# A change to a kernel

A Trainium2 kernel in raw Bass. Each change is traced through the code before it is run; then its result is given, and at the end why.

## The inputs

From the reference program:

~~~python
kernel_name = 'mk_macaron_d2_jaxref_r8_3be298'
~~~

The reference program's inputs, by name, type and shape:

~~~text
L0_attn_x: float32 [1, 1024, 256]
L0_attn_Wq: float32 [256, 256]
L0_attn_bq: float32 [256]
L0_attn_Wk: float32 [256, 256]
L0_attn_bk: float32 [256]
L0_attn_Wv: float32 [256, 256]
L0_attn_bv: float32 [256]
L0_attn_Wo: float32 [256, 256]
L0_attn_bo: float32 [256]
L0_ffn_w1: float32 [1024, 256]
L0_ffn_b1: float32 [1024]
L0_ffn_w2: float32 [256, 1024]
L0_ffn_b2: float32 [256]
L1_attn_in_proj_weight: float32 [1024, 256]
L1_attn_conv1d_weight: float32 [512, 4]
L1_attn_x_proj_weight: float32 [160, 512]
L1_attn_dt_proj_weight: float32 [512, 128]
L1_attn_dt_proj_bias: float32 [512]
L1_attn_A_log: float32 [512, 16]
L1_attn_D: float32 [512]
L1_attn_out_proj_weight: float32 [256, 512]
L1_ffn_centroids: float32 [16, 256]
L1_ffn_gate_bias: float32 [16]
L1_ffn_wg_s: float32 [256, 256]
L1_ffn_wu_s: float32 [256, 256]
L1_ffn_wd_s: float32 [256, 256]
L1_ffn_wg: float32 [16, 256, 128]
L1_ffn_wu: float32 [16, 256, 128]
L1_ffn_wd: float32 [16, 128, 256]
~~~

## The kernel

This version passes the check below. Parts that the changes do not touch are left out, as marked.

~~~python
from contextlib import ExitStack
import numpy as np
import concourse.bass as bass
from concourse import mybir
F = mybir.dt.float32
R = mybir.dt.float32r
BF = mybir.dt.bfloat16
U32 = mybir.dt.uint32
ALU = mybir.AluOpType
ACT = mybir.ActivationFunctionType
AX = mybir.AxisListType.X
P = 128
S = 1024
D = 256
NT = S // P
CH = 512
NCH = S // CH
TC = CH // P
FF = 1024
NH = 16
DI = 512
DN = 16
NE = 16
EPS = 1e-5
NB = (2 * S + NE * (P - 1)) // P
WB = 4
CONST = {}
# ... lines 28 to 32 left out
NCONST = _at
WSTAGE = {"qkv": 1536, "o": 512, "in": 2048, "xp": 768, "dt": 512, "outw": 1024, "cen": 32, "sh": 1536}
class Line:
    def __init__(self, engine, sem):
        self.e, self.sem, self.n, self.waited = engine, sem, 0, {}
    def wait(self, *tokens):
        for t in tokens:
            if t is None:
                continue
            if isinstance(t, list):
                self.wait(*t)
                continue
            key, sem, v = t
            if self.waited.get(key, 0) < v:
                self.waited[key] = v
                self.e.wait_ge(sem, v)
    def __call__(self, fn, *tokens, inc=True):
        self.wait(*tokens)
        if not inc:
            fn(self.e)
            return None
        self.n += 1
        fn(self.e).then_inc(self.sem, 1)
        return (self.sem.name, self.sem, self.n)
    @property
    def last(self):
        return (self.sem.name, self.sem, self.n) if self.n else None
class Slots:
    def __init__(self, items):
        self.free = [(i, []) for i in items]
    def get(self):
        return self.free.pop(0)
    def put(self, item, *tokens):
        self.free.append((item, list(tokens)))
class Area:
    def __init__(self, t, n):
        self.t, self.n, self.at = t, n, 0
    def take(self, n):
        a = self.at
        self.at += n
        assert self.at <= self.n, (self.at, self.n)
        return self.t[:, a:a + n]
def build(nc, d):
    ctx = ExitStack()
    with ctx:
        def sb(name, shape, dt):
            return ctx.enter_context(nc.sbuf_tensor(name, shape, dt))
        nsem = [0]
        def sem(name):
            nsem[0] += 1
            return ctx.enter_context(nc.semaphore(name))
        PS = ctx.enter_context(nc.psum_tensor("PS", [P, 8, 512], F))
        X = sb("X", [P, NT, D], F)
        C = sb("C", [P, NCONST], F)
# ... lines 87 to 89 left out
        XN = sb("XN", [P, 2, 2, NCH, CH], R)
        HOT = sb("HOT", [P, 32], R)
        TRI = sb("TRI", [P, 2 * P], BF)
        SM = sb("SM", [P, 320], F)
        early = ExitStack()
        NRA, NFA = 22528, 17792
        RA = early.enter_context(nc.sbuf_tensor("RA", [P, NRA], R))
        FA = early.enter_context(nc.sbuf_tensor("FA", [P, NFA], F))
        GX = nc.dram_tensor("GX", [NB * P, D], F, kind="Internal").ap()
        GY = nc.dram_tensor("GY", [NB * P, D], F, kind="Internal").ap()
# ... lines 100 to 105 left out
        def cst(name):
            a, n = CONST[name]
            return C[:, a:a + n]
        ident = cst("ident")
        identb, maskS, maskT = (BC16[:, i * P:(i + 1) * P] for i in range(3))
        class Chan:
            def __init__(self, name):
                self.sem, self.n = sem(name), 0
            def __call__(self, out, in_, *tokens):
                sp.wait(*tokens)
                self.n += 16
                nc.sync.dma_start(out, in_).then_inc(self.sem, 16)
                return (self.sem.name, self.sem, self.n)
        def everyone():
            return [x.last for x in lines]
        banks = Slots([PS[:, i, :] for i in range(8)])
        def mm(out, lhsT, rhs, start, stop, *tokens, inc=False, skip=False):
            return pe(lambda e: e.matmul(out, lhsT, rhs, start=start, stop=stop, skip_group_check=skip),
                      *tokens, inc=inc)
        def group(out, pairs, *tokens, start=True, stop=True, skip=False):
            t = None
            for i, (a, b) in enumerate(pairs):
                t = mm(out, a, b, start and i == 0, stop and i == len(pairs) - 1,
                       *(tokens if i == 0 else ()), inc=i == len(pairs) - 1, skip=skip)
            return t
        def three(a, b):
            return [(a[0], b[0]), (a[1], b[0]), (a[0], b[1])]
        def tr(out, in_, *tokens, inc=True):
            return pe(lambda e: e.matmul(out, in_, ident, start=True, stop=True, is_transpose=True),
                      *tokens, inc=inc)
        def split(hi, lo, src, *tokens, on=None):
            on = on or act
            if on is act:
                t1 = act(lambda e: e.activation(hi, src, ACT.Copy), *tokens)
            else:
                t1 = on(lambda e: e.tensor_copy(hi, src), *tokens)
            t2 = dve(lambda e: e.tensor_tensor(lo, src, hi.bitcast(F), ALU.subtract), t1, *tokens)
            return [t1, t2]
# ... lines 144 to 146 left out
        t_c16 = Chan("s_b16")(b16, d["b16"])
        t_tri = dve(lambda e: e.tensor_copy(TRI[:, :], b16[:, 384:640]), t_c16)
        t_c16 = dve(lambda e: e.tensor_copy(BC16[:, :], b16[:, 0:384]), t_c16)
# ... lines 150 to 183 left out
        t_eps = pool(lambda e: e.memset(mhalf, -0.5))
        def norm(ch, tmps, st, t_in, t_xnfree, pair=False):
            tk = []
            for i in range(TC):
# ... lines 188 to 200 left out
            for i in range(TC):
                t = ch * TC + i
                tmp, fr = tmps.get()
                n = dve(lambda e: e.tensor_scalar(tmp, X[:, t, :], st[:, 24 + 2 * i:25 + 2 * i], rs[:, i:i + 1],
                                                  ALU.subtract, ALU.mult), a, *fr)
                tr(b0[:, i * P:i * P + P], tmp[:, 0:P], n, t_c, *f0, inc=False)
                p = tr(b1[:, i * P:i * P + P], tmp[:, P:2 * P], *f1)
                tmps.put(tmp, p)
            out = []
            for k, b in ((0, b0), (1, b1)):
                tt = split(XN[:, 0, k, ch, :], XN[:, 1, k, ch, :], b, p, t_xnfree)
                if not pair:
                    banks.put(b, *tt)
                out += tt
            if pair:
                banks2.put(bp, *out)
            return out, n
        def xn(k, ch, a=0, b=CH):
            return (XN[:, 0, k, ch, a:b], XN[:, 1, k, ch, a:b])
        def ffn0(t_in):
            bar = everyone()
            ra, fa = Area(RA, NRA), Area(FA, NFA)
            H = [ra.take(8 * CH).rearrange("p (f n) -> p f n", f=8) for _ in range(2)]
            t_hfree = [None] * 8
            hs = Slots([fa.take(CH) for _ in range(4)])
            tmps = Slots([fa.take(D) for _ in range(4)])
            sts = [fa.take(40) for _ in range(NCH)]
            t_out = [None] * NT
            for ln in lines:
                ln.wait(bar)
            for ch in range(NCH):
# ... lines 232 to 234 left out
                xa = X[:, ch * TC:ch * TC + TC, :]
                t_b = pool(lambda e: e.tensor_tensor(xa, xa, b2h.unsqueeze(1).broadcast_to([P, TC, D]), ALU.add),
                           t_n, t_b2h)
                accs = [banks.get() for _ in range(TC)]
                t_h = []
                def down(f):
                    for i in range(TC):
                        acc, fr = accs[i]
                        t = group(acc[:, 0:D], [(Hh[:, f, i * P:i * P + P], W2Q[:, f, :]),
                                                (Hl[:, f, i * P:i * P + P], W2Q[:, f, :])],
                                  t_h[f], t_w2q, *(fr if f == 0 else ()), start=f == 0, stop=f == 7)
                        if f == 7:
                            accs[i] = (acc, t)
                    t_hfree[f] = t
                for f in range(8):
# ... lines 250 to 262 left out
                for i in range(TC):
                    acc, t = accs[i]
                    xt = X[:, ch * TC + i, :]
                    t = dve(lambda e: e.scalar_tensor_tensor(xt, acc[:, 0:D], 0.5, xt, ALU.mult, ALU.add), t, t_b)
                    banks.put(acc, t)
                    t_out[ch * TC + i] = t
            return t_out
        def stage_of():
            return [FA[:, NFA - 3072:NFA - 1536], FA[:, NFA - 1536:NFA]]
        wst = stage_of()
        ch_w = [Chan("s_wst0"), Chan("s_wst1")]
        def attention(t_in):
            bar = everyone()
            for ln in lines:
                ln.wait(bar)
            ra, fa = Area(RA, NRA), Area(FA, NFA - 3072)
            Wq = [ra.take(1536).rearrange("p (k n) -> p k n", k=2) for _ in range(2)]
            Wo = [ra.take(512).rearrange("p (k n) -> p k n", k=2) for _ in range(2)]
            KT = ra.take(8 * S).rearrange("p (j n) -> p j n", j=8)
            QT = ra.take(8 * CH).rearrange("p (j n) -> p j n", j=8)
            Qall = ra.take(TC * 1024)
            kk = ra.take(2048)
            Ks = Slots([kk[:, 0:1024], kk[:, 1024:2048]])
            V = fa.take(8 * 512).rearrange("p (t n) -> p t n", t=8)
            PT = Slots([fa.take(1024) for _ in range(8)])
            sets = Slots([])
            set0 = (fa.take(512), fa.take(512), fa.take(512))
            raw = fa.take(512)
            sts_ = [fa.take(40) for _ in range(NCH)]
            rc = fa.take(16)
            M = fa.take(16)
            att = wst[0][:, 0:1024].rearrange("p (t n) -> p t n", t=TC)
            w1_ = wst[1]
            set1 = (w1_[:, 0:512], w1_[:, 512:1024], w1_[:, 1024:1536])
            t = ch_w[0](wst[0], d["qkv"], bar)
            t_wq = split(Wq[0].rearrange("p k n -> p (k n)"), Wq[1].rearrange("p k n -> p (k n)"), wst[0], t, on=dve)
            t = ch_w[1](wst[1][:, 0:512], d["o"], bar)
            t_wo = split(Wo[0].rearrange("p k n -> p (k n)"), Wo[1].rearrange("p k n -> p (k n)"), wst[1][:, 0:512], t, on=dve)
            t_wst = [t_wq[1], t_wo[1]]
            sets.free = [(set0, []), (set1, list(t_wst))]
            t_attfree = list(t_wst)
            pads = []
            Qv = Qall.bitcast(F).rearrange("p (t h c) -> p (t h) c", t=TC, c=64)
            pads.append(pool(lambda e: e.memset(Qv[:, :, 32:48], 0.0)))
            kv = kk.bitcast(F).rearrange("p (t h c) -> p (t h) c", t=2, c=64)
            pads.append(pool(lambda e: e.memset(kv[:, :, 32:34], -1.0)))
            pads.append(pool(lambda e: e.memset(kv[:, :, 34:48], 0.0)))
            vv = V.rearrange("p t (h c) -> p (t h) c", c=32)
            pads.append(pool(lambda e: e.memset(vv[:, :, 16:17], 1.0)))
            pads.append(pool(lambda e: e.memset(vv[:, :, 17:32], 0.0)))
            t_out = [None] * NT
            Q4 = Qall.rearrange("p (t h c) -> p t h c", t=TC, c=64)
            shared = {"raw": None, "kt": [], "qfree": None, "att": t_attfree, "qt": [None] * 4}
            def project(ch):
                qkv0, f0_ = sets.get()
                tmps = Slots([qkv0[1][:, 0:256], qkv0[1][:, 256:512], qkv0[2][:, 0:256], qkv0[2][:, 256:512]])
                tmps.free = [(x, list(f0_)) for x, _ in tmps.free]
                t_xn, t_n = norm(ch, tmps, sts_[ch], t_in, None, pair=True)
                sets.put(qkv0, *[f for _, f in tmps.free])
                xa = X[:, ch * TC:ch * TC + TC, :]
                bo = cst("bo").unsqueeze(1).broadcast_to([P, TC, D])
                t_b = pool(lambda e: e.tensor_tensor(xa, xa, bo, ALU.add), t_n, t_c)
                if ch:
                    z_ = pool(lambda e: e.memset(Qv[:, :, 32:34], 0.0), shared["qfree"])
                else:
                    z_ = pads
                t_q = []
                yield
                for i in range(TC):
                    t = ch * TC + i
                    A = [xn(k, ch, i * P, i * P + P) for k in range(2)]
                    bk, fr = banks2.get()
                    m0 = group(bk[:, 0, :], [p for k in range(2) for p in three(A[k], [w[:, k, 0:512] for w in Wq])],
                               t_xn, t_wq, *fr)
                    m1 = group(bk[:, 1, 0:256], [p for k in range(2) for p in three(A[k], [w[:, k, 512:768] for w in Wq])])
                    yield
                    st, fs = sets.get()
                    qk, t1b, t2b = st
# ... lines 341 to 344 left out
                    r2 = dve(lambda e: e.tensor_tensor(vt, bk[:, 1, 0:256].rearrange("p (h c) -> p h c", c=16), bv, ALU.add),
                             m1, pads)
                    banks2.put(bk, r1, r2)
                    cs = cst("CC")[:, t * 16:t * 16 + 16].unsqueeze(1).broadcast_to([P, 32, 16])
                    q3 = qk.rearrange("p (h c) -> p h c", c=16)
                    o3 = t1b.rearrange("p (h c) -> p h c", c=16)
                    w3 = t2b.rearrange("p (h c) -> p h c", c=16)
                    se = cst("SS")[:, t * 16:t * 16 + 8].unsqueeze(1).broadcast_to([P, 32, 8])
                    so = cst("SS")[:, t * 16 + 8:t * 16 + 16].unsqueeze(1).broadcast_to([P, 32, 8])
                    a = pool(lambda e: e.tensor_tensor(o3, q3, cs, ALU.mult), r1, *fs)
                    b = dve(lambda e: e.tensor_tensor(w3[:, :, 0:8], q3[:, :, 8:16], se, ALU.mult), r1)
                    c = dve(lambda e: e.tensor_tensor(w3[:, :, 8:16], q3[:, :, 0:8], so, ALU.mult))
                    yield
                    r = dve(lambda e: e.tensor_tensor(qk, t1b, t2b, ALU.add), a, b, c)
                    rq = qk[:, 0:256].rearrange("p (h c) -> p h c", c=16)
# ... lines 360 to 370 left out
                    t_q.append([e1, e2, e3])
                    yield
                    bk, fr = banks2.get()
                    for jj in range(8):
                        p = tr(bk[:, jj // 4, (jj % 4) * P:(jj % 4) * P + P], ks[:, jj * P:jj * P + P].bitcast(F),
                               g1, g2, g3, *fr, inc=jj == 7)
                    Ks.put(ks, p)
                    dst = KT[:, :, t * P:t * P + P]
                    src = bk.rearrange("p b (j n) -> p (b j) n", n=P)
                    if i % 2:
                        tk = act(lambda e: e.activation(dst, src, ACT.Copy), p)
                    else:
                        tk = dve(lambda e: e.tensor_copy(dst, src), p)
                    banks2.put(bk, tk)
                    shared["kt"].append(tk)
                    yield
                shared["q", ch] = [t_q, z_]
                shared["b", ch] = t_b
            def turn(ch, g, toks, free, on):
                bk, fr = banks2.get()
                for b in range(2):
                    j = 2 * g + b
                    for i in range(TC):
                        p = tr(bk[:, b, i * P:i * P + P], Qall[:, i * 1024 + j * P:i * 1024 + j * P + P].bitcast(F),
                               toks, *fr, inc=b == 1 and i == TC - 1)
                dst = QT[:, 2 * g:2 * g + 2, :]
                if on is act:
                    tk = act(lambda e: e.activation(dst, bk, ACT.Copy), p, free)
                else:
                    tk = dve(lambda e: e.tensor_copy(dst, bk), p, free)
                banks2.put(bk, tk)
                return tk, p
            def maxima(ch, g):
                tq, _ = turn(ch, g, shared["q", ch], shared["qt"][g], dve)
                yield
                M3 = M.rearrange("p (t h) -> p t h", t=TC)
                Ms = M3
                kt_ = list(shared["kt"])
                t_m = shared.get("m")
                for i in range(TC):
                    w = (ch * TC + i + 1) * P
                    for hh in range(4):
                        j, o = 2 * g + hh // 2, 64 * (hh % 2)
                        bk, fr = banks2.get()
                        flat = bk.rearrange("p b n -> p (b n)")
                        for c0 in range(0, w, 512):
                            c1 = min(w, c0 + 512)
                            mm(flat[:, c0:c1], QT[o:o + 64, j, i * P:i * P + P], KT[o:o + 64, j, c0:c1], True,
                               c1 < w, tq, kt_, *fr)
                        m = mm(flat[:, w - P:w], identb, maskS, False, True, t_c16, inc=True)
                        r = dve(lambda e: e.reduce_max(M3[:, i, hh:hh + 1], flat[:, 0:w], AX), m, t_m)
                        banks2.put(bk, r)
                        yield
                a = dve(lambda e: e.tensor_copy(Q4[:, :, 4 * g:4 * g + 4, 32], M3), r)
                b = dve(lambda e: e.tensor_tensor(Q4[:, :, 4 * g:4 * g + 4, 33], M3, Q4[:, :, 4 * g:4 * g + 4, 32].bitcast(F),
                                                  ALU.subtract), a)
                shared["m"] = b
                yield
                shared["q2", g], shared["qfree"] = turn(ch, g, [a, b], m, dve if ch == 0 else dve)
            def heads(ch, g):
                nk = ch * TC + TC
                pend = None
                acc = None
                tq2 = shared["q2", g]
                def pv(kp, slots):
                    t = None
                    for u in range(2):
                        kt = 2 * kp + u
                        c0 = max(0, (kt - ch * TC) * P)
                        for hh in range(4):
                            pt, te = slots[hh]
                            t = mm(acc[0][32 * hh:32 * hh + 32, c0:CH], V[:, kt, (4 * g + hh) * 32:(4 * g + hh) * 32 + 32],
                                   pt[:, u * 512 + c0:u * 512 + CH], kt == 0, kt == nk - 1, te, *acc[1],
                                   inc=hh == 3 and u == 1)
                    for pt, te in slots:
                        PT.put(pt, t)
                    return t
                for kp in range(nk // 2 + 1):
                    if kp < nk // 2:
                        slots = []
                        for hh in range(4):
                            j, o = 2 * g + hh // 2, 64 * (hh % 2)
                            bk, fr = banks2.get()
                            pt, fp = PT.get()
                            for u in range(2):
                                kt = 2 * kp + u
                                c0 = max(0, (kt - ch * TC) * P)
                                diag = kt >= ch * TC
                                t = mm(bk[:, u, c0:CH], KT[o:o + 64, j, kt * P:kt * P + P], QT[o:o + 64, j, c0:CH],
                                       True, not diag, tq2, *fr, inc=not diag)
                                if diag:
                                    t = mm(bk[:, u, c0:c0 + P], identb, maskT, False, True, inc=True)
                            c0 = max(0, (2 * kp - ch * TC) * P)
                            c1 = max(0, (2 * kp + 1 - ch * TC) * P)
                            p2 = pt.rearrange("p (u n) -> p u n", u=2)
                            if c0 == c1:
                                te = act(lambda e: e.activation(p2, bk, ACT.Exp, scale=0.25), t, *fp)
                            else:
                                te = act(lambda e: e.activation(p2[:, 0, c0:], bk[:, 0, c0:], ACT.Exp, scale=0.25), t, *fp)
                                te = act(lambda e: e.activation(p2[:, 1, c1:], bk[:, 1, c1:], ACT.Exp, scale=0.25), t)
                            banks2.put(bk, te)
                            slots.append((pt, te))
                            yield
                    if pend:
                        if pend[0] == 0:
                            acc = banks.get()
                        t = pv(*pend)
                        yield
                    pend = (kp, slots)
                shared["qt"][g] = t
                t = dve(lambda e: e.tensor_copy(raw, acc[0]), t, shared["raw"])
                banks.put(acc[0], t)
                yield
                bk, fr = banks.get()
                for i in range(TC):
                    p = tr(bk[:, i * P:i * P + P], raw[:, i * P:i * P + P], t, *fr, inc=i == TC - 1)
                shared["raw"] = p
                b4 = bk.rearrange("p (t h c) -> p t h c", h=4, c=32)
                r3 = rc.rearrange("p (t h) -> p t h", h=4)
                a = dve(lambda e: e.reciprocal(r3, b4[:, :, :, 16]), p, shared.get("rc"))
                o4 = att[:, :, g * 64:g * 64 + 64].rearrange("p t (h c) -> p t h c", c=16)
                a = dve(lambda e: e.tensor_tensor(o4, b4[:, :, :, 0:16], r3.unsqueeze(3).broadcast_to([P, TC, 4, 16]),
                                                  ALU.mult), a, shared["att"])
                shared["rc"] = a
                banks.put(bk, a)
            def output(ch):
                yield
                bk, fr = banks2.get()
                for i in range(TC):
                    for k in range(2):
                        p = tr(bk[:, k, i * P:i * P + P], att[:, i, k * P:k * P + P], shared["rc"], *fr,
                               inc=i == TC - 1 and k == 1)
                shared["att"] = p
                AT = [XN[:, s_, :, ch, :] for s_ in range(2)]
                tt = split(AT[0], AT[1], bk, p)
                banks2.put(bk, *tt)
                yield
                for i in range(TC):
                    bk, fr = banks.get()
                    A = [[a[:, k, i * P:i * P + P] for a in AT] for k in range(2)]
                    m = group(bk[:, 0:D], [q for k in range(2) for q in three(A[k], [w[:, k, :] for w in Wo])],
                              tt, t_wo, *fr)
                    xt = X[:, ch * TC + i, :]
                    t = dve(lambda e: e.tensor_tensor(xt, bk[:, 0:D], xt, ALU.add), m, shared["b", ch])
                    banks.put(bk, t)
                    t_out[ch * TC + i] = t
                    yield
            def chain(*gens):
                for g_ in gens:
                    yield from g_
            def weave(*gens):
                live_ = [list(x) for x in gens]
                while live_:
                    for x in list(live_):
                        for _ in range(x[1]):
                            try:
                                next(x[0])
                            except StopIteration:
                                live_.remove(x)
                                break
            weave((project(0), 1))
            weave((maxima(0, 0), 1))
            for g in range(3):
                weave((maxima(0, g + 1), 2), (heads(0, g), 1))
            weave((chain(heads(0, 3), output(0)), 1), (project(1), 2))
            weave((maxima(1, 0), 1))
# ... lines 537 to 547 left out
        def experts(t_in):
# ... lines 549 to 555 left out
            WS = [[ra.take(768) for _ in range(2)] for _ in range(2)]
            H = Slots([[ra.take(CH) for _ in range(2)] for _ in range(3)])
            st_, cen = [fa.take(40) for _ in range(NCH)], fa.take(32)
            XT = fa.take(NT * D).rearrange("p (t n) -> p t n", t=NT)
            tmps = Slots([XT[:, i, :] for i in range(NT)])
            bufs = Slots([fa.take(CH) for _ in range(4)])
            small = Area(fa.take(1100), 1100)
            xin = Slots([fa.take(WB * D) for _ in range(2)])
            yout = Slots([fa.take(WB * D) for _ in range(2)])
            xts = Slots([fa.take(2 * D) for _ in range(2)])
            hb = Slots([fa.take(2 * P) for _ in range(2)])
            sg = Slots([fa.take(2 * P) for _ in range(2)])
            hts = Slots([fa.take(2 * P) for _ in range(2)])
            yg = Slots([fa.take(D) for _ in range(4)])
            sts = [bufs.free[0][0], None]
            sts = [fa.take(768) for _ in range(2)]
            t = ch_w[0](cen, d["cen"], bar)
# ... lines 573 to 583 left out
            for ch in range(NCH):
                for i in range(TC):
                    A = [xn(k, ch, i * P, i * P + P) for k in range(2)]
# ... lines 587 to 589 left out
            def t8(n):
                return small.take(NT * n).rearrange("p (t e) -> p t e", t=NT)
# ... lines 592 to 594 left out
            i1, i2 = small.take(NT).bitcast(U32), small.take(NT).bitcast(U32)
            nblk, endb, base, one16 = (small.take(16) for _ in range(4))
            eid = small.take(32).bitcast(U32)
            cmp_ = bufs.free[0][0][:, 0:NB * 16].rearrange("p (b e) -> p b e", e=16)
            es = small.take(32)
            z = dve(lambda e: e.memset(one16, 1.0))
# ... lines 601 to 616 left out
            fin = [None] * NT
            def down(n, ch, hh, tt):
                for i in range(TC):
                    t = ch * TC + i
                    acc, f_ = accs[t // 2]
                    o = acc[:, (t % 2) * D:(t % 2) * D + D]
                    fin[t] = group(o, three([x[:, i * P:i * P + P] for x in hh], [x[:, 512:768] for x in WS[n]]), tt,
                                   *(f_ if n == 0 else ()), start=n == 0 and t % 2 == 0, stop=n == 1, skip=True)
                H.put(hh, fin[t])
            def gateup(n, ch):
                bg, fg = banks.get()
                bu, fu = banks.get()
                X2 = [xn(k, ch) for k in range(2)]
                w = WS[n]
                mg = group(bg, [q for k in range(2) for q in three([x[:, k * 256:k * 256 + P] for x in w], X2[k])],
                           t_ws[n], t_xns[ch], *fg)
                mu = group(bu, [q for k in range(2) for q in three([x[:, k * 256 + P:k * 256 + 2 * P] for x in w], X2[k])], *fu)
                s_, fs = bufs.get()
                t = act(lambda e: e.activation(s_, bg, ACT.Silu), mg, *fs)
                banks.put(bg, t)
                return n, ch, bu, mu, s_, t
            def middle(n, ch, bu, mu, s_, t):
                h, fh = bufs.get()
                t = dve(lambda e: e.scalar_tensor_tensor(h, s_, 0.1, bu, ALU.mult, ALU.mult), t, mu, *fh)
                banks.put(bu, t)
                bufs.put(s_, t)
                hh, fhh = H.get()
                tt = split(hh[0], hh[1], h, t, *fhh, on=dve)
                bufs.put(h, *tt)
                return n, ch, hh, tt
# ... lines 647 to 661 left out
            for o, s_, ii in ((o1, s1, i1), (o2, s2, i2)):
# ... lines 663 to 665 left out
                t_i.append(dve(lambda e: e.tensor_copy(ii, s_), a))
            pool.wait(t_i, t_n, t_gx if u_ == 0 else None, t_gxfree[0])
            for t in range(NT):
                for ii in (i1, i2):
# ... lines 670 to 710 left out
            def fetch(gi):
                a, b = groups[gi]
                x_, f_ = xin.get()
                t = ch_g[gi % 2](x_.rearrange("p (b n) -> p b n", n=D)[:, 0:b - a, :], gx3[:, a:b, :], t_sc, *f_)
                return x_, t
# ... lines 716 to 758 left out
            def stage3(pi, regs, h_, q):
                a, b = pairs[pi]
                bk, fr = banks.get()
                for u in range(b - a):
                    p = tr(bk[:, u * P:u * P + P], h_[:, u * P:u * P + P], q, *fr, inc=u == b - a - 1)
                hb.put(h_, p)
                ht, fh = hts.get()
                w = (b - a) * P
                t = dve(lambda e: e.tensor_copy(ht[:, 0:w], bk[:, 0:w]), p, *fh)
                banks.put(bk, t)
                return regs, ht, t
# ... lines 770 to 805 left out
            t_gxfree[0] = [gs[-1][1], gs[-2][1]]
            pool.wait(t_st)
            t_out = [None] * NT
            for t in range(NT):
                ys_ = []
                for ii in (i1, i2):
                    y_, f_ = yg.get()
                    pool.wait(*f_)
                    nc.gpsimd.indirect_dma_start(y_, None, GY, bass.IndirectOffsetOnAxis(ap=ii[:, t:t + 1], axis=0))\
                        .then_inc(s_gath[t], 16)
# ... lines 816 to 826 left out
        def mamba(t_in):
# ... lines 828 to 831 left out
            def wsplit(name, n, i):
                out = [ra.take(n) for _ in range(2)]
                tk = []
                for a in range(0, n, 1536):
                    b = min(n, a + 1536)
                    t = ch_w[i % 2](wst[i % 2][:, 0:b - a], d[name][:, a:b], bar, wst_free[i % 2])
                    tt = split(out[0][:, a:b], out[1][:, a:b], wst[i % 2][:, 0:b - a], t, on=dve)
                    wst_free[i % 2] = tt
                    tk += tt
                    i += 1
                return out, tk, i
# ... lines 843 to 849 left out
            DT = [ra.take(CH) for _ in range(2)]
# ... lines 851 to 873 left out
            for ch in range(NCH):
# ... lines 875 to 939 left out
                live = {}
                pend = []
                def spread_b(n):
                    return mm(bb, HOT[0:64, n:n + 1].broadcast_to([64, P]), BCt[0:64, :], True, True, t_bb, t_hot,
                              *live.get("b", bfree), inc=True)
                def store_b(g):
                    s_, f_ = bs.get()
                    t = act(lambda e: e.activation(s_, bb, ACT.Copy), g, *f_)
                    live["b"] = [t]
                    return s_, t
                def bring_c(n):
                    return mm(cb, HOT[0:64, 16 + n:17 + n].broadcast_to([64, P]), BCt[0:64, :], True, True,
                              *live.get("c", cfree), inc=True)
                def close():
                    n, m, h_, t3, gC = pend.pop(0)
                    c_, fc_ = shc.get()
                    t4 = dve(lambda e: e.tensor_tensor(c_, h_, cb, ALU.mult), t3, gC(), *fc_)
                    sh.put(h_, t4, live.get("s"))
                    live["c"] = [t4]
                    if m == 3 and n + 1 < DN:
                        tc[n + 1] = bring_c(n + 1)
                    yb, fy = ys[m]
                    gy[m] = mm(yb, ident, c_, n == 0, n == DN - 1, t4, *(fy if n == 0 else ()), inc=True)
                    shc.put(c_, gy[m])
                nb = store_b(spread_b(0))
                tc = {0: bring_c(0)}
                for n in range(DN):
                    Bs, t_B = nb
                    for m in range(4):
                        if m == 0 and n + 1 < DN:
                            gb = spread_b(n + 1)
                        k = 16 * m + n
                        (a_, _), fa_ = ab.get()
                        fa_ = fa_ or _
                        t1 = act(lambda e: e.activation(a_, dl[:, m, :], ACT.Exp, scale=An[:, k:k + 1]), t_dl[m], t_an, *fa_)
                        b_, fb_ = sbb.get()
                        t2 = pool(lambda e: e.tensor_tensor(b_, uu[:, m, :], Bs, ALU.mult), t_u[m], t_B, *fb_)
                        h_, fh_ = sh.get()
                        init = state[:, k:k + 1] if ch else 0.0
                        t3 = dve(lambda e: e.tensor_tensor_scan(h_, a_, b_, init, ALU.mult, ALU.add), t1, t2, t_st, *fh_)
                        ab.put((a_, _), t3)
                        sbb.put(b_, t3)
                        if len(pend) == 2:
                            close()
                        if m == 2 and n + 1 < DN:
                            nb = store_b(gb)
                        if ch + 1 < NCH:
                            live["s"] = dve(lambda e: e.tensor_copy(state[:, k:k + 1], h_[:, CH - 1:CH]), t3)
                        pend.append((n, m, h_, t3, lambda n=n: tc[n]))
                    bs.put(Bs, t2)
                while pend:
                    close()
                t_bc = pe.last
                t_st = live.get("s")
                for x in ((cb, live["c"]), (bb, live["b"])):
                    banks.put(x[0], *x[1])
                for (a_, _), f in ab.free:
                    banks.put(a_, *f)
                t_y, t_ys = [], []
# ... lines 999 to 1006 left out
                    t_y += [a] + tt
                P3 = [w.rearrange("p (k n) -> p k n", k=4) for w in Wp]
                for i in range(TC):
                    bk, fr = banks.get()
                    g = group(bk[:, 0:D], [q for k in range(4) for q in three([x[:, k, i * P:i * P + P] for x in XC2],
                                                                              [w[:, k, :] for w in P3])], t_ys, t_wp, *fr)
                    xt = X[:, ch * TC + i, :]
                    a = dve(lambda e: e.tensor_tensor(xt, bk[:, 0:D], xt, ALU.add), g)
                    banks.put(bk, a)
                    t_out[ch * TC + i] = a
                t_xc2 = g
                t_y.append(g)
            return t_out
        class Pairs:
            def get(self):
                if not self.own:
                    raise AssertionError
                return self.own.pop(0)
            def put(self, bk, *tokens):
                self.own.append((bk, list(tokens)))
        banks2 = Pairs()
        def lend():
            frs = {}
            got = [banks.get() for _ in range(8)]
            for b, f in got:
                frs[b.offset] = (b, f)
            order = sorted(frs)
            lst = [frs[o] for o in order]
            banks2.own = [(PS[:, 2 * i:2 * i + 2, :], lst[2 * i][1] + lst[2 * i + 1][1]) for i in range(3)]
            for b, f in lst[6:]:
                banks.put(b, *f)
        def unlend():
            for bk, f in banks2.own:
                banks.put(bk[:, 0, :], *f)
                banks.put(bk[:, 1, :], *f)
            banks2.own = []
        zt = FA[:, 14000:14000 + D]
        t_zero = pool(lambda e: e.memset(zt, 0.0))
        t_gx = Chan("s_gz")(GX.rearrange("(b p) d -> p b d", p=P), zt.unsqueeze(1).broadcast_to([P, NB, D]), t_zero, t_w2q)
        t = ffn0(t_x)
        for ln in lines:
            ln.wait(t_gx)
        lend()
        t = attention(t)
        unlend()
        early.close()
        NRA, NFA = 10240, 17088
        WE = sb("WE", [P, NE * 768], F)
        RA = sb("RB", [P, NRA], R)
        FA = sb("FB", [P, NFA], F)
        wst = stage_of()
        t_we = [Chan(f"s_we{i}")(WE[:, i * 3072:i * 3072 + 3072], d["wr"][:, i * 3072:i * 3072 + 3072], everyone())
                for i in range(4)]
        t = ffn0(t)
        t = experts(t)
        t = mamba(t)
        t = experts(t)
        co = Chan("s_out")
# ... lines 1065 to 1067 left out
def layout(i):
    f = np.float32
    x = np.asarray(i["L0_attn_x"])[0]
    def kt(w, k):
        return np.ascontiguousarray(w.reshape(k, P, -1).transpose(1, 0, 2))
    perm = np.array([h * 16 + c for h in range(NH) for c in list(range(0, 16, 2)) + list(range(1, 16, 2))])
# ... lines 1074 to 1080 left out
    CC = np.concatenate([cos, cos], axis=1).reshape(NT, P, 16).transpose(1, 0, 2).reshape(P, NT * 16)
    SS = np.concatenate([-sin, sin], axis=1).reshape(NT, P, 16).transpose(1, 0, 2).reshape(P, NT * 16)
# ... lines 1083 to 1086 left out
    def rows(v):
        return np.broadcast_to(np.asarray(v)[None, :], (P, len(v)))
    def cols(v, k):
        return np.asarray(v).reshape(k, P, -1).transpose(1, 0, 2).reshape(P, -1)
# ... lines 1091 to 1111 left out
    return {
        "x": np.ascontiguousarray(x.reshape(NT, P, D).transpose(1, 0, 2)),
        "cst": np.ascontiguousarray(cst.astype(f)),
        "b16": np.concatenate([np.eye(P, dtype=f), mS, mT, np.triu(np.ones((P, P), f), 1), np.ones((P, P), f)], axis=1).astype(f),
        "w1": kt(g["L0_ffn_w1"].T, 2).reshape(P, 2048), "w2": kt(g["L0_ffn_w2"].T, 8).reshape(P, 2048),
        "qkv": kt(wqkv, 2).reshape(P, 1536), "o": kt(g["L0_attn_Wo"].T, 2).reshape(P, 512),
        "in": kt(g["L1_attn_in_proj_weight"].T, 2).reshape(P, 2048), "xp": kt(xp, 4).reshape(P, 768),
        "dt": np.ascontiguousarray(g["L1_attn_dt_proj_weight"].T), "outw": kt(g["L1_attn_out_proj_weight"].T, 4).reshape(P, 1024),
        "cen": kt(g["L1_ffn_centroids"].T, 2).reshape(P, 32), "we": np.ascontiguousarray(we[0:2]), "wr": np.ascontiguousarray(we[2:].transpose(1, 0, 2).reshape(P, NE * 768)),
    }
def kernel(**inputs):
    import concourse.bacc as bacc
    from concourse.bass_utils import run_bass_kernel_spmd as run
    arrays = {f"in_{k}": v for k, v in layout(inputs).items()}
    nc = bacc.Bacc("TRN2", target_bir_lowering=False, num_devices=1)
    d = {}
    for k, v in arrays.items():
        d[k[3:]] = nc.dram_tensor(k, v.shape, mybir.dt.from_np(v.dtype), kind="ExternalInput").ap()
    d["out"] = nc.dram_tensor("out", (P, NT, D), F, kind="ExternalOutput").ap()
# ... lines 1131 to 1135 left out
~~~

## The check

Each version is built for the chip and then run in the instruction-level simulator with its race detector on. The run must end, and the outputs must be finite and agree with the reference within bounds. A version can fail by a data race, a semaphore race, a deadlock, NaN or inf, wrong values, a read of memory that it has not written, or a refusal by the build. The simulator fills memory that was never written with NaN and refuses most reads of bytes that still belong to an earlier tile.

## Change 1, to the kernel above

~~~diff
--- before.py
+++ after.py
@@ -284,13 +284,15 @@
             kk = ra.take(2048)
             Ks = Slots([kk[:, 0:1024], kk[:, 1024:2048]])
             V = fa.take(8 * 512).rearrange("p (t n) -> p t n", t=8)
-            PT = Slots([fa.take(1024) for _ in range(8)])
+            PT = Slots([fa.take(CH) for _ in range(16)])
+            LAG = 2
             sets = Slots([])
             set0 = (fa.take(512), fa.take(512), fa.take(512))
             raw = fa.take(512)
             sts_ = [fa.take(40) for _ in range(NCH)]
             rc = fa.take(16)
             M = fa.take(16)
+            Mn = fa.take(16)
             att = wst[0][:, 0:1024].rearrange("p (t n) -> p t n", t=TC)
             w1_ = wst[1]
             set1 = (w1_[:, 0:512], w1_[:, 512:1024], w1_[:, 1024:1536])
@@ -404,23 +406,51 @@
                 tq, _ = turn(ch, g, shared["q", ch], shared["qt"][g], dve)
                 yield
                 M3 = M.rearrange("p (t h) -> p t h", t=TC)
-                Ms = M3
+                N3 = Mn.rearrange("p (t h) -> p t h", t=TC)
                 kt_ = list(shared["kt"])
                 t_m = shared.get("m")
+                rs_ = []
+                if ch == 0:
+                    rs_.append(dve(lambda e: e.memset(N3[:, 0, :], -3.4e38), t_m))
+                def score(out, i, hh, c0, c1, start, stop, *toks, inc=False):
+                    j, o = 2 * g + hh // 2, 64 * (hh % 2)
+                    return mm(out, QT[o:o + 64, j, i * P:i * P + P], KT[o:o + 64, j, c0:c1], start, stop, *toks, inc=inc)
                 for i in range(TC):
-                    w = (ch * TC + i + 1) * P
-                    for hh in range(4):
-                        j, o = 2 * g + hh // 2, 64 * (hh % 2)
+                    w = (ch * TC + i) * P
+                    if i % 2 == 0:
                         bk, fr = banks2.get()
-                        flat = bk.rearrange("p b n -> p (b n)")
-                        for c0 in range(0, w, 512):
-                            c1 = min(w, c0 + 512)
-                            mm(flat[:, c0:c1], QT[o:o + 64, j, i * P:i * P + P], KT[o:o + 64, j, c0:c1], True,
-                               c1 < w, tq, kt_, *fr)
-                        m = mm(flat[:, w - P:w], identb, maskS, False, True, t_c16, inc=True)
-                        r = dve(lambda e: e.reduce_max(M3[:, i, hh:hh + 1], flat[:, 0:w], AX), m, t_m)
+                        for u in range(2):
+                            d0 = w + u * P
+                            m = mm(bk[:, u, :], identb, maskS.unsqueeze(1).broadcast_to([P, 4, P]), True, False, t_c16, tq, kt_, *fr)
+                            for hh in range(4):
+                                m = score(bk[:, u, hh * P:hh * P + P], i + u, hh, d0, d0 + P, False, hh == 3, inc=hh == 3)
+                        bv_ = bk.rearrange("p b (h n) -> p (b h) n", n=P)
+                        r = dve(lambda e: e.reduce_max(M[:, i * 4:i * 4 + 8], bv_, AX), m, t_m)
                         banks2.put(bk, r)
+                        rs_.append(r)
                         yield
+                    if not w:
+                        continue
+                    hpb = 2 if w <= 256 else 1
+                    per = 2 * hpb if w <= 512 else 1
+                    for h0 in range(0, 4, per):
+                        bk, fr = banks2.get()
+                        if per == 1:
+                            flat = bk.rearrange("p b n -> p (b n)")
+                            score(flat[:, 0:512], i, h0, 0, 512, True, True, tq, kt_, *fr)
+                            m = score(flat[:, 512:w], i, h0, 512, w, True, True, inc=True)
+                            r = dve(lambda e: e.reduce_max(N3[:, i, h0:h0 + 1], flat[:, 0:w], AX), m, t_m)
+                        else:
+                            for u in range(per):
+                                m = score(bk[:, u // hpb, (u % hpb) * w:(u % hpb) * w + w], i, h0 + u, 0, w, True, True, tq, kt_,
+                                          *fr, inc=u == per - 1)
+                            src = bk[:, :, 0:hpb * w].rearrange("p b (h n) -> p b h n", h=hpb)
+                            dst = N3[:, i, h0:h0 + per].rearrange("p (b h) -> p b h", b=2)
+                            r = dve(lambda e: e.reduce_max(dst, src, AX), m, t_m)
+                        banks2.put(bk, r)
+                        rs_.append(r)
+                        yield
+                r = dve(lambda e: e.tensor_tensor(M, M, Mn, ALU.max), rs_)
                 a = dve(lambda e: e.tensor_copy(Q4[:, :, 4 * g:4 * g + 4, 32], M3), r)
                 b = dve(lambda e: e.tensor_tensor(Q4[:, :, 4 * g:4 * g + 4, 33], M3, Q4[:, :, 4 * g:4 * g + 4, 32].bitcast(F),
                                                   ALU.subtract), a)
@@ -429,59 +459,47 @@
                 shared["q2", g], shared["qfree"] = turn(ch, g, [a, b], m, dve if ch == 0 else dve)
             def heads(ch, g):
                 nk = ch * TC + TC
-                pend = None
+                pend = []
                 acc = None
                 tq2 = shared["q2", g]
-                def pv(kp, slots):
-                    t = None
-                    for u in range(2):
-                        kt = 2 * kp + u
-                        c0 = max(0, (kt - ch * TC) * P)
-                        for hh in range(4):
-                            pt, te = slots[hh]
-                            t = mm(acc[0][32 * hh:32 * hh + 32, c0:CH], V[:, kt, (4 * g + hh) * 32:(4 * g + hh) * 32 + 32],
-                                   pt[:, u * 512 + c0:u * 512 + CH], kt == 0, kt == nk - 1, te, *acc[1],
-                                   inc=hh == 3 and u == 1)
+                def pv(kt, slots):
+                    c0 = max(0, (kt - ch * TC) * P)
+                    for hh in range(4):
+                        pt, te = slots[hh]
+                        t = mm(acc[0][32 * hh:32 * hh + 32, c0:CH], V[:, kt, (4 * g + hh) * 32:(4 * g + hh) * 32 + 32],
+                               pt[:, c0:CH], kt == 0, kt == nk - 1, te, *acc[1], inc=hh == 3)
                     for pt, te in slots:
                         PT.put(pt, t)
                     return t
-                for kp in range(nk // 2 + 1):
-                    if kp < nk // 2:
+                for kt in range(nk + LAG):
+                    if kt < nk:
                         slots = []
+                        c0 = max(0, (kt - ch * TC) * P)
                         for hh in range(4):
                             j, o = 2 * g + hh // 2, 64 * (hh % 2)
-                            bk, fr = banks2.get()
+                            bk, fr = banksT.get()
                             pt, fp = PT.get()
-                            for u in range(2):
-                                kt = 2 * kp + u
-                                c0 = max(0, (kt - ch * TC) * P)
-                                diag = kt >= ch * TC
-                                t = mm(bk[:, u, c0:CH], KT[o:o + 64, j, kt * P:kt * P + P], QT[o:o + 64, j, c0:CH],
-                                       True, not diag, tq2, *fr, inc=not diag)
-                                if diag:
-                                    t = mm(bk[:, u, c0:c0 + P], identb, maskT, False, True, inc=True)
-                            c0 = max(0, (2 * kp - ch * TC) * P)
-                            c1 = max(0, (2 * kp + 1 - ch * TC) * P)
-                            p2 = pt.rearrange("p (u n) -> p u n", u=2)
-                            if c0 == c1:
-                                te = act(lambda e: e.activation(p2, bk, ACT.Exp, scale=0.25), t, *fp)
-                            else:
-                                te = act(lambda e: e.activation(p2[:, 0, c0:], bk[:, 0, c0:], ACT.Exp, scale=0.25), t, *fp)
-                                te = act(lambda e: e.activation(p2[:, 1, c1:], bk[:, 1, c1:], ACT.Exp, scale=0.25), t)
-                            banks2.put(bk, te)
+                            t = mm(bk[:, c0:CH], KT[o:o + 64, j, kt * P:kt * P + P], QT[o:o + 64, j, c0:CH],
+                                   True, True, tq2, *fr, inc=True)
+                            te = act(lambda e: e.activation(pt[:, c0:], bk[:, c0:], ACT.Exp, scale=0.25), t, *fp)
+                            banksT.put(bk, te)
+                            if kt >= ch * TC:
+                                dd = pt[:, c0:c0 + P]
+                                te = pool(lambda e: e.affine_select(out=dd, in_=dd, compare_op=ALU.is_ge, fill=0.0, base=0,
+                                                                    pattern=[[1, P]], channel_multiplier=-1), te)
                             slots.append((pt, te))
                             yield
-                    if pend:
-                        if pend[0] == 0:
+                        pend.append((kt, slots))
+                    if kt >= LAG:
+                        if kt == LAG:
                             acc = banks.get()
-                        t = pv(*pend)
+                        t = pv(*pend.pop(0))
                         yield
-                    pend = (kp, slots)
                 shared["qt"][g] = t
                 t = dve(lambda e: e.tensor_copy(raw, acc[0]), t, shared["raw"])
                 banks.put(acc[0], t)
                 yield
-                bk, fr = banks.get()
+                bk, fr = banksT.get()
                 for i in range(TC):
                     p = tr(bk[:, i * P:i * P + P], raw[:, i * P:i * P + P], t, *fr, inc=i == TC - 1)
                 shared["raw"] = p
@@ -492,7 +510,7 @@
                 a = dve(lambda e: e.tensor_tensor(o4, b4[:, :, :, 0:16], r3.unsqueeze(3).broadcast_to([P, TC, 4, 16]),
                                                   ALU.mult), a, shared["att"])
                 shared["rc"] = a
-                banks.put(bk, a)
+                banksT.put(bk, a)
             def output(ch):
                 yield
                 bk, fr = banks2.get()
@@ -506,13 +524,13 @@
                 banks2.put(bk, *tt)
                 yield
                 for i in range(TC):
-                    bk, fr = banks.get()
+                    bk, fr = banksT.get()
                     A = [[a[:, k, i * P:i * P + P] for a in AT] for k in range(2)]
                     m = group(bk[:, 0:D], [q for k in range(2) for q in three(A[k], [w[:, k, :] for w in Wo])],
                               tt, t_wo, *fr)
                     xt = X[:, ch * TC + i, :]
                     t = dve(lambda e: e.tensor_tensor(xt, bk[:, 0:D], xt, ALU.add), m, shared["b", ch])
-                    banks.put(bk, t)
+                    banksT.put(bk, t)
                     t_out[ch * TC + i] = t
                     yield
             def chain(*gens):
@@ -1025,6 +1043,7 @@
             def put(self, bk, *tokens):
                 self.own.append((bk, list(tokens)))
         banks2 = Pairs()
+        banksT = Slots([])
         def lend():
             frs = {}
             got = [banks.get() for _ in range(8)]
@@ -1032,14 +1051,16 @@
                 frs[b.offset] = (b, f)
             order = sorted(frs)
             lst = [frs[o] for o in order]
-            banks2.own = [(PS[:, 2 * i:2 * i + 2, :], lst[2 * i][1] + lst[2 * i + 1][1]) for i in range(3)]
-            for b, f in lst[6:]:
-                banks.put(b, *f)
+            banks2.own = [(PS[:, 2 * i:2 * i + 2, :], lst[2 * i][1] + lst[2 * i + 1][1]) for i in range(2)]
+            banksT.free = lst[4:7]
+            banks.put(lst[7][0], *lst[7][1])
         def unlend():
             for bk, f in banks2.own:
                 banks.put(bk[:, 0, :], *f)
                 banks.put(bk[:, 1, :], *f)
             banks2.own = []
+            for b, f in banksT.free:
+                banks.put(b, *f)
         zt = FA[:, 14000:14000 + D]
         t_zero = pool(lambda e: e.memset(zt, 0.0))
         t_gx = Chan("s_gz")(GX.rearrange("(b p) d -> p b d", p=P), zt.unsqueeze(1).broadcast_to([P, NB, D]), t_zero, t_w2q)
~~~

### Trace

1. Hunks in order.
- `PT`: 16 slots of 512 columns instead of 8 of 1024; `LAG = 2`.
- `Mn = fa.take(16)`: new maxima buffer in FA.
- `maxima`: diagonal blocks go into one pair with a broadcast `maskS` matmul first; off-diagonal scores reduce into `N3`; memset of `N3[:, 0, :]`; `M = max(M, Mn)`.
- `heads`: one key tile per trip, single banks from `banksT`, mask matmul replaced by `affine_select` on GpSimd, `pv` lagging two tiles.
- Tail of `heads` and `output`: `banks` becomes `banksT`.
- `lend`/`unlend`: two pairs (banks 0-3), `banksT` banks 4-6, `banks` bank 7.

2. Space. fa takes: V 4096, PT 8192, set0 1536, raw 512, `sts_` 80, rc 16, M 16, Mn 16 = 14464 columns against 17792 - 3072 = 14720, that is 57856 of 58880 bytes. The assert in `Area.take` holds.

3. Can a `get` meet an empty pool at build time? `maxima` puts each pair back before its `yield`. `turn` and `output` do the same. In `project` the QKV pair is taken, held across a `yield`, then put after `r2`; `norm` with `pair=True` holds its pair without yielding. Woven with `project(1)` only `output(0)` takes a second pair, so at most 2 are out. `banksT`: each score bank is put before the `yield`; the tail and `output` likewise. `banks` has bank 7 alone: `acc` is taken at kt == 2 and put after the copy to `raw`; successive `heads` calls do not overlap in the printed weaves. Lines 188-200 (norm), 341-344, 360-370 (project) and 537-547 are left out. PT: before `pv(kt-2)`, tiles kt-2, kt-1, kt are held: 12 of 16 slots. `unlend` returns 4 + 3 banks beside bank 7: eight again.

4. Diagonal blocks, ch=0, i=0: w=0, u=0: mask matmul with start writes all 512 columns of `bk[:, 0, :]`, then four scores at columns 0, 128, 256, 384 add with start false; query tile i+u=0, keys 0:128. u=1: tile 1, keys 128:256. ch=1, i=2: d0 = 768 and 896, tiles 6 and 7. The Trainium skill, "PSUM — Partial Sum Buffer", states that a matmul without `first_mm` adds where the bit is set; the mask matmul set it on every column. `M[:, i*4:i*4+8]` is laid out (t h), matching `(b h)`. `m` is the last matmul of u=1. The broadcast rhs keeps dim 0 as partitions with a zero step later, bf16 on both operands, output exactly one bank.

5. Do those four scores run from different row tiles into one bank? `score` uses `QT[o:o + 64, ...]` and `KT[o:o + 64, ...]` with `o = 64 * (hh % 2)`. hh=0 reads partitions 0:64, hh=1 partitions 64:128, hh=2 0:64, hh=3 64:128. The Trainium skill, "TensorE: Matmul & The Clock Gate", states that the row position of a tile comes from where `lhsT`/`rhs` start in SBUF, and that matmuls in distinct row groups run concurrently. So hh=0 is row tile 0 and hh=1 row tile 64. Both write bank `bk[:, u]` on all 128 partitions, columns 0:128 and 128:256.

6. Is there a wait between them? The call is `score(..., False, hh == 3, inc=hh == 3)`; with no tokens `Line.__call__` emits no wait, and with `inc=False` no increment. Only queue order separates them. The PSUM page cited in step 4 states that different row tiles may not access one bank at the same time, that software must synchronise them, and that two such writes into one bank × quadrant raised the collision error when measured. Disjoint columns do not help. In the old `maxima` each `hh` had its own pair, and old `heads` likewise one pair per `hh`, so two 64-row tiles never shared a bank. This is a new PSUM bank conflict, first at `maxima(0, 0)`, i=0, u=0, between hh=0 and hh=1.

7. Off-diagonal, i=1, ch=0: w=128, hpb=2, per=4: u=0,1 into bank 0 at columns 0:128 and 128:256, u=2,3 into bank 1. Heads h0+0 and h0+1 have o=0 and o=64, again one bank, and the tokens `tq, kt_, *fr` were already met at u=0, so `waited` suppresses them. The same conflict recurs for w=128 and w=256. w=384 and 512: hpb=1, per=2, one head per bank. w=640..896: per=1, one head over two banks. Each of these matmuls has start and stop; a later start clears bits only, data stays for the reduce.

8. Who writes `Mn` before the max? ch=0: memset row 0, reduces rows 1-3. ch=1: w=512, 640, 768, 896, all rows. The memset and the reduces wait `t_m`, the previous `b`, which follows the previous max through `a` and `r`. The max waits all of `rs_`; `a` waits `r`. -3.4e38 is finite in fp32 and loses against the diagonal maximum. Read-after-write on VectorE is covered by tokens here.

9. `heads`, ch=0, kt=0: c0=0, scores for all 512 queries, unmasked. Masked entries are exp(0.25(s - max)) and can exceed 1; inf needs s - max above about 355, which the printed lines do not bound but normalised inputs make unlikely. `affine_select` keeps where column - partition >= 0, query at or after key, and fills 0; it acts on SBUF `pt`, legal for GpSimd, waits the exp token, and `pv` waits its token. Columns beyond c0+128 are covered since the select follows the exp. kt=3: c0=384; `pv` reads only `pt[:, 384:512]`, which exp wrote. Reuse: exp waits `*fp`, the last `pv` matmul, itself after the select. Score banks rotate 4, 5, 6, each reuse waiting the exp `te` put before reassignment, so heads with different `o` meet a bank only after a semaphore. In place on GpSimd, each core touches its own partitions.

10. Waits removed. The `maskT` matmul had none. `shared["qt"][g]` is the last `pv` token, later than all score reads of QT. `turn(..., m, ...)` uses the last matmul of `maxima`: ch=0, i=3, the last score with inc. `acc` on bank 7 waits `*acc[1]`, the earlier copy to `raw`. `pv` writes column tiles in distinct quadrants with full 128-row operands, allowed. Every token refers to an instruction issued earlier, so no cycle forms.

11. Weighing. Pools, space, indices and semaphore tokens close. The fault that remains is steps 5-7: score matmuls from row tiles 0 and 64 written back to back into one bank with no wait, present in every call of `maxima` and first met before any `heads`. A build refusal of the broadcast rhs or the select, and exp overflow, are only possibilities. The forecast is a PSUM bank conflict in `maxima(0, 0)`.

Verdict before the run: it fails with a data race (chance of passing: 27 in 100).

### Result

The version failed with a data race.

~~~text
PsumBankConflict: PSUM bank conflict (core 0): PE WRITE(PS) and the earlier PE WRITE(PS) both use PSUM bank 0, partitions 0-31, and nothing orders them: the earlier instruction is PE instruction #308 and engine PE is only synchronized with PE instructions through #306. PSUM collision: two Tensor Engine matmuls from different row tiles (stationary operands at SBUF partitions 0 and 64, tiling mode 64x128) write the same PSUM bank quadrant (partitions 0-127 and 0-127) without ordering. The PE array runs different row tiles of one tiling mode concurrently; on trn2 this is NRT error 1004 (PSUM_COLLISION) at 4 or more fp32 columns per matmul and silently wrong sums at 1-2 columns.
Prior Instruction I-890 :  PE Matmult out=[dt.float32@PS_set:[[4096, 128], [1, 128]]] in=[dt.float32r@RA_set+4096:[[22528, 64], [1, 128]], dt.float32r@RA_set+12288:[[22528, 64], [1, 128]]] start_tensor_calc=False stop_tensor_calc=False tile_size=(64, 128) tile_position=(0, 0) 
Current Instruction I-891 :  PE Matmult out=[dt.float32@PS_set+128:[[4096, 128], [1, 128]]] in=[dt.float32r@RA_set+1445888:[[22528, 64], [1, 128]], dt.float32r@RA_set+1454080:[[22528, 64], [1, 128]]] start_tensor_calc=False stop_tensor_calc=False tile_size=(64, 128) tile_position=(64, 0) 
~~~

## Trying a fix

Steps 5 to 7 found it. The prior I-890 (PE #308, partition 0, tile position (0, 0)) is the `hh=0` diagonal score; the current I-891 (partition 64, position (64, 0), offset `PS_set+128`) is `hh=1`. Giving each row tile its own bank mends both diagonal and off-diagonal scores.

~~~diff
--- before.py
+++ after.py
@@ -421,10 +421,11 @@
                         bk, fr = banks2.get()
                         for u in range(2):
-                            d0 = w + u * P
                             m = mm(bk[:, u, :], identb, maskS.unsqueeze(1).broadcast_to([P, 4, P]), True, False, t_c16, tq, kt_, *fr)
-                            for hh in range(4):
-                                m = score(bk[:, u, hh * P:hh * P + P], i + u, hh, d0, d0 + P, False, hh == 3, inc=hh == 3)
-                        bv_ = bk.rearrange("p b (h n) -> p (b h) n", n=P)
-                        r = dve(lambda e: e.reduce_max(M[:, i * 4:i * 4 + 8], bv_, AX), m, t_m)
+                            for s in range(4):
+                                d0 = w + (s // 2) * P
+                                m = score(bk[:, u, s * P:s * P + P], i + s // 2, u + 2 * (s % 2), d0, d0 + P, False, s == 3, inc=s == 3)
+                        bv_ = bk.rearrange("p b (s n) -> p b s n", n=P)
+                        mv_ = M[:, i * 4:i * 4 + 8].rearrange("p (s b) -> p b s", b=2)
+                        r = dve(lambda e: e.reduce_max(mv_, bv_, AX), m, t_m)
                         banks2.put(bk, r)
                         rs_.append(r)
@@ -443,8 +444,8 @@
                         else:
                             for u in range(per):
-                                m = score(bk[:, u // hpb, (u % hpb) * w:(u % hpb) * w + w], i, h0 + u, 0, w, True, True, tq, kt_,
+                                m = score(bk[:, u % 2, (u // 2) * w:(u // 2) * w + w], i, h0 + u, 0, w, True, True, tq, kt_,
                                           *fr, inc=u == per - 1)
                             src = bk[:, :, 0:hpb * w].rearrange("p b (h n) -> p b h n", h=hpb)
-                            dst = N3[:, i, h0:h0 + per].rearrange("p (b h) -> p b h", b=2)
+                            dst = N3[:, i, h0:h0 + per].rearrange("p (h b) -> p b h", b=2)
                             r = dve(lambda e: e.reduce_max(dst, src, AX), m, t_m)
                         banks2.put(bk, r)
~~~

Bank `u` now receives only heads of parity `u`, so scores from row tiles 0 and 64 never share a bank before the reduce. Slot `s` of bank `b` maps to column `2*s+b`, which is tile `s//2`, head `b+2*(s%2)`; the off-diagonal output follows the same order. No space or semaphore count changes. Risks are the strided reduce output, the broadcast mask group and a fault in `heads` that the first message hid, such as the select; a pass is likelier. Chance of passing: 77 in 100.

The patched version passed the check.

The run confirms that the patched version passes the check; it was not run on a chip. The patch cures the fault by placement, with no added wait, and gives up none of the packing. The first message stopped at the diagonal scores, so the off-diagonal hunk is not proven alone. "Bank `u` now receives only heads of parity `u`" is false at `per == 1`: there one head, of either parity, fills both banks.

## Why change 1 failed

The rule is in the message and in the Trainium skill, "PSUM — Partial Sum Buffer": different row tiles must not write one bank at once, and software has to synchronise them. The old loops took a fresh pair per `hh` and waited on `*fr` before a pair was used again.

A chip would be harmed: at 128 columns per matmul, message and page both give error 1004.

The trace in hindsight. The forecast was right, by the real cause. Steps 5 and 6 decided it and named the exact pair of matmuls.

Step 6 is false in "two 64-row tiles never shared a bank". Three pairs rotated over four heads, so in old `maxima(0, 0)` hh=0 (o=0) and hh=3 (o=64) used the same pair, ordered by `*fr`.

Step 3 rested partly on left-out lines of `norm`, `project` and the later weaves. Step 9 guessed that exp stays finite. The build accepted the broadcast rhs and `affine_select`, and the patched version keeps both and passes, which settles those two doubts for the simulator and these inputs only.

To carry over. When a change packs several matmul outputs into one PSUM bank, list the start partition of each matmul's SBUF operands. Matmuls from different row tiles of one tiling mode (here 0 and 64, mode 64x128) whose outputs share a 32-partition quadrant need separate banks, or a wait or an explicit drain between them, even at disjoint columns.
